# A change to a kernel

A Trainium2 kernel in raw Bass. Each change is traced through the code before it is run; then its result is given, and at the end why.

## The inputs

The reference program's inputs, by name, type and shape:

~~~text
L0_attn_x: float32 [4, 256, 256]
L0_attn_W_qkvz: float32 [12288, 256]
L0_attn_W_ba: float32 [64, 256]
L0_attn_conv_w: float32 [8192, 4]
L0_attn_dt_bias: float32 [32]
L0_attn_A_log: float32 [32]
L0_attn_norm_w: float32 [128]
L0_attn_W_out: float32 [256, 4096]
L0_ffn_sw1: float32 [2, 256, 176]
L0_ffn_sb1: float32 [2, 176]
L0_ffn_sw2: float32 [2, 176, 256]
L0_ffn_sb2: float32 [2, 256]
L0_ffn_rw1: float32 [32, 256, 176]
L0_ffn_rb1: float32 [32, 176]
L0_ffn_rw2: float32 [32, 176, 256]
L0_ffn_rb2: float32 [32, 256]
L0_ffn_router_w: float32 [256, 32]
L0_ffn_router_b: float32 [32]
~~~

## The kernel

This version passes the check below. Parts that the changes do not touch are left out, as marked.

~~~python
from contextlib import ExitStack
import numpy as np
import concourse.bass as bass
from concourse import mybir
F32 = mybir.dt.float32
F16 = mybir.dt.float16
U8 = mybir.dt.uint8
ALU = mybir.AluOpType
ACT = mybir.ActivationFunctionType
AX = mybir.AxisListType.X
P = 128
B, S, D = 4, 256, 256
# ... lines 13 to 16 left out
TOK = B * S
# ... lines 18 to 52 left out
TABLE = [
    ("y0", 1, 2, 2), ("ss", 0, 0, 2), ("acc", 0, 3, 3), ("end", 20, None, 3), ("g", 1, 2, 2), ("lo", 1, None, 1), ("y1", 1, 2, 2),
    ("ln", 0, 0, 2), ("n16", 0, 0, 1), ("weights", 1, None, 1), ("rr", 1, 2, 2), ("kk", 0, 1, 1), ("rex", 0, 0, 2),
    ("evict", 17, None, 1), ("y2", 1, 2, 2), ("ht", 0, 0, 2), ("kk", 1, 1, 1), ("eye", 1, 2, 1), ("fill", 0, None, 0), ("exp", 0, 1, 1),
    ("mask", 0, 1, 1), ("rest", 0, None, 0), ("nt", 0, 1, 1), ("cross", 0, 1, 1), ("cw", 0, None, 0), ("at", 0, 0, 1), ("o", 0, 1, 2),
    ("evict", 0, None, 0), ("n16", 0, 1, 1), ("at", 1, 0, 1), ("tap", 0, None, 0), ("vn", 1, 2, 2), ("w", 0, 0, 1), ("tap", 1, None, 0),
    ("sqr", 0, 1, 2), ("end", 32, None, 2), ("fill", 1, None, 0), ("hth", 0, 0, 2), ("t", 0, 0, 1), ("hsum", 0, 1, 2),
    ("rest", 1, None, 0), ("cap", 0, 2, 1), ("tap", 2, None, 0), ("x", 1, 0, 1), ("u", 0, 0, 1), ("xe", 1, 0, 1), ("fill", 2, None, 0),
    ("qx", 0, 0, 1), ("evict", 1, None, 0), ("hz", 0, 1, 2), ("w", 1, 0, 1), ("htl", 0, 0, 2), ("t", 1, 0, 1), ("rest", 2, None, 0),
    ("tap", 3, None, 0), ("at", 0, 1, 1), ("x", 2, 0, 1), ("ss", 0, 1, 2), ("xe", 2, 0, 1), ("u", 1, 0, 1), ("qx", 1, 0, 1),
    ("exb", 0, 1, 1), ("tap", 4, None, 0), ("w", 2, 0, 1), ("ln", 0, 1, 2), ("at", 1, 1, 1), ("row", 0, 2, 1), ("proj", 0, 0, 2),
    ("t", 2, 0, 1), ("nl", 0, 0, 1), ("rex", 0, 1, 2), ("tap", 5, None, 0), ("evict", 2, None, 0), ("kk", 0, 2, 1), ("u", 2, 0, 1),
    ("cap", 1, 2, 1), ("acc", 0, 0, 2), ("exp", 0, 2, 1), ("x", 3, 0, 1), ("ht", 0, 1, 2), ("kk", 1, 2, 1), ("fill", 3, None, 0),
    ("tap", 6, None, 0), ("hth", 0, 1, 2), ("xe", 3, 0, 1), ("rest", 3, None, 0), ("mask", 0, 2, 1), ("htl", 0, 1, 2),
    ("tap", 7, None, 0), ("w", 3, 0, 1), ("cross", 0, 2, 1), ("evict", 3, None, 0), ("o", 0, 2, 2), ("t", 3, 0, 1), ("nl", 0, 1, 1),
    ("cap", 0, 3, 1), ("tap", 8, None, 0), ("cap", 1, 3, 1), ("u", 3, 0, 1), ("x", 4, 0, 1), ("sqr", 0, 2, 2), ("proj", 0, 1, 2),
    ("nt", 0, 2, 1), ("xe", 4, 0, 1), ("hsum", 0, 2, 2), ("hz", 0, 2, 2), ("exb", 0, 2, 1), ("n16", 0, 2, 1), ("w", 4, 0, 1),
    ("tap", 9, None, 0), ("exp", 0, 3, 1), ("fill", 4, None, 0), ("qx", 0, 1, 1), ("t", 4, 0, 1), ("rest", 4, None, 0), ("nl", 0, 2, 1),
    ("tap", 10, None, 0), ("x", 5, 0, 1), ("ss", 0, 2, 2), ("u", 4, 0, 1), ("xe", 5, 0, 1), ("at", 0, 2, 1), ("evict", 4, None, 0),
    ("tap", 11, None, 0), ("w", 5, 0, 1), ("qx", 1, 1, 1), ("ln", 0, 2, 2), ("t", 5, 0, 1), ("fill", 5, None, 0), ("wo", 1, None, 1),
    ("tap", 12, None, 0), ("exb", 0, 3, 1), ("rest", 5, None, 0), ("rex", 0, 2, 2), ("end", 33, None, 2), ("row", 0, 0, 0),
    ("at", 1, 2, 1), ("row", 0, 3, 1), ("acc", 0, 1, 2), ("x", 6, 0, 1), ("kk", 0, 3, 1), ("wo", 2, None, 1), ("xe", 6, 0, 1),
    ("tap", 13, None, 0), ("evict", 5, None, 0), ("u", 5, 0, 1), ("kk", 1, 3, 1), ("qx", 0, 2, 1), ("owts", 0, None, 0),
    ("tap", 14, None, 0), ("mask", 0, 3, 1), ("fill", 6, None, 0), ("silu", 0, None, 0), ("tap", 15, None, 0), ("w", 6, 0, 1),
    ("at", 0, 3, 1), ("rest", 6, None, 0), ("u", 6, 0, 1), ("cross", 0, 3, 1), ("tap", 16, None, 0), ("y0", 0, 0, 1), ("o", 0, 3, 2),
    ("end", 34, None, 2), ("g", 0, 0, 1), ("sc", 0, None, 0), ("tap", 17, None, 0), ("evict", 6, None, 0), ("wo", 0, None, 0),
    ("nt", 0, 3, 1), ("y1", 0, 0, 1), ("tap", 18, None, 0), ("n16", 0, 3, 1), ("fill", 7, None, 0), ("sqr", 0, 3, 2), ("end", 0, None, 2),
    ("rr", 0, 0, 1), ("at", 1, 3, 1), ("silu", 1, None, 0), ("tap", 19, None, 0), ("w", 0, 2, 1), ("y2", 0, 0, 1), ("t", 0, 2, 1),
    ("rest", 7, None, 0), ("vn", 0, 0, 1), ("tap", 20, None, 0), ("x", 1, 2, 1), ("evict", 7, None, 0), ("v0s", 0, 0, 1), ("u", 0, 2, 1),
    ("fill", 8, None, 0), ("xe", 1, 2, 1), ("tap", 21, None, 0), ("cap", 0, 0, 0), ("w", 1, 2, 1), ("hsum", 0, 3, 2), ("end", 1, None, 2),
    ("end", 2, None, 2), ("silu", 2, None, 0), ("t", 1, 2, 1), ("p", 0, 0, 1), ("tap", 22, None, 0), ("eye", 0, 0, 0), ("cap", 1, 0, 0),
    ("x", 2, 2, 1), ("rest", 8, None, 0), ("u", 1, 2, 1), ("xe", 2, 2, 1), ("tap", 23, None, 0), ("sq", 0, None, 0), ("cap", 0, 1, 0),
    ("w", 2, 2, 1), ("hz", 0, 3, 2), ("end", 3, None, 2), ("end", 4, None, 2), ("fill", 9, None, 0), ("t", 2, 2, 1),
    ("evict", 8, None, 0), ("rest", 9, None, 0), ("silu", 3, None, 0), ("ht", 0, 2, 2), ("x", 3, 2, 1), ("fill", 10, None, 0),
    ("u", 2, 2, 1), ("xe", 3, 2, 1), ("rest", 10, None, 0), ("r1h", 0, 0, 1), ("evict", 9, None, 0), ("w", 3, 2, 1), ("hth", 0, 2, 2),
    ("end", 35, None, 2), ("t", 3, 2, 1), ("fill", 11, None, 0), ("evict", 10, None, 0), ("htl", 0, 2, 2), ("end", 36, None, 2),
    ("u", 3, 2, 1), ("y0", 1, 0, 1), ("cap", 1, 1, 0), ("x", 4, 2, 1), ("rest", 11, None, 0), ("xe", 4, 2, 1), ("qx", 1, 2, 1),
    ("fill", 14, None, 0), ("g", 1, 0, 1), ("w", 4, 2, 1), ("nl", 0, 3, 1), ("evict", 11, None, 0), ("t", 4, 2, 1), ("y1", 1, 0, 1),
    ("hi", 0, None, 0), ("u", 4, 2, 1), ("qx", 0, 3, 1), ("evict", 14, None, 0), ("x", 5, 2, 1), ("fill", 12, None, 0), ("rr", 1, 0, 1),
    ("xe", 5, 2, 1), ("lo", 0, None, 0), ("y2", 1, 0, 1), ("w", 5, 2, 1), ("eye", 1, 0, 0), ("t", 5, 2, 1), ("ss", 0, 3, 2),
    ("u", 5, 2, 1), ("evict", 12, None, 0), ("x", 6, 2, 1), ("fill", 13, None, 0), ("xe", 6, 2, 1), ("vn", 1, 0, 1), ("w", 6, 2, 1),
    ("fill", 15, None, 0), ("evict", 13, None, 0), ("u", 6, 2, 1), ("eye", 0, 2, 0), ("nexp", 0, None, 0), ("y0", 0, 2, 1),
    ("proj", 0, 2, 2), ("end", 40, None, 1), ("qx", 1, 3, 1), ("g", 0, 2, 1), ("nmul", 0, None, 0), ("qsq", 0, None, 0), ("ln", 0, 3, 2),
    ("end", 5, None, 2), ("end", 6, None, 2), ("end", 7, None, 2), ("end", 8, None, 2), ("y1", 0, 2, 1), ("exb", 0, 0, 0),
    ("evict", 15, None, 0), ("acc", 0, 2, 2), ("row", 0, 1, 0), ("kk", 0, 0, 0), ("exp", 0, 0, 0), ("rr", 0, 2, 1), ("kk", 1, 0, 0),
    ("rex", 0, 3, 2), ("end", 9, None, 2), ("y2", 0, 2, 1), ("mask", 0, 0, 0), ("fill", 16, None, 0), ("vn", 0, 2, 1),
    ("end", 30, None, 1), ("fill", 17, None, 0), ("ht", 0, 3, 2), ("cross", 0, 0, 0), ("v0s", 0, 2, 1), ("o", 0, 0, 1), ("hth", 0, 3, 2),
    ("evict", 16, None, 0), ("htl", 0, 3, 2), ("end", 10, None, 2), ("p", 0, 2, 1), ("sqr", 0, 0, 1), ("hi", 1, None, 0), ("hz", 0, 0, 1),
    ("hsum", 0, 0, 1), ("proj", 0, 3, 2), ("end", 11, None, 2), ("end", 12, None, 2), ("end", 37, None, 2), ("end", 38, None, 2),
    ("r1h", 0, 2, 1), ("end", 31, None, 1), ("nt", 0, 0, 0),
# ... lines 103 to 105 left out
def sequence():
    for n in range(-4, HQK + 4):
        for what, k, b, lag in TABLE:
# ... lines 109 to 113 left out
            if what == "end" and g != HQK - 1:
                continue
            if (-1 if what == "weights" else 0) <= g < HQK:
                yield what, k, (None, g)
            if g == 0 and what == "tap" and k % 3 == 2 and k // 3 < GATES:
                yield "gate", k // 3, (None, 0)
def shape_constants():
# ... lines 121 to 128 left out
    eye16 = np.broadcast_to(np.eye(P, dtype=np.float16)[:, None], (P, 5, P)).copy()
    eye16[:, 4] *= -1
# ... lines 131 to 136 left out
    return c32, eye16, lev
def build(nc, x, wqkvz, wba, convw, dtb, alog, normw, wout, wm, b1, b2, rw, rb, c32, eye16, lev, gsc, rowsc, out):
    ctx = ExitStack()
    with ctx:
        def sb(name, shape, dt=F32):
            return ctx.enter_context(nc.sbuf_tensor(name, shape, dt))
        def sem(name):
            return ctx.enter_context(nc.semaphore(name))
# ... lines 145 to 155 left out
        eye = sb("eye", [P, 5, P], F16)
# ... lines 157 to 172 left out
        wo = sb("wo", [P, 2, D])
        wohl = sb("wohl", [P, 2, 2, 2, D], F16)
        cw = sb("cw", [P, 2, 4, 4])
        sil = sb("sil", [P, 4, TOK])
        xn = sil[:, 0:2].rearrange("p a (t d) -> p (a t) d", d=D)
        sq = sb("sq", [P, TOK])
        rs = sq
        qsq = sb("qsq", [P, 2, TOK])
# ... lines 181 to 195 left out
        t16 = sb("t16", [P, 2, 8, P], F16)
        u16 = sb("u16", [P, 2, 8, P], F16)
# ... lines 198 to 210 left out
        hT = hz
        hthl = sb("hthl", [P, 2, 2, 2, 2, P], F16)
        wms = wt[:].rearrange("p k n -> p (k n)").rearrange("p (r n) -> p r n", r=WR)
        b1s = sb("b1s", [P, NK])
        b2s = sb("b2s", [NE, D])
        rws = sb("rws", [P, KT, NE - NSH])
        rbs = sb("rbs", [P, NE - NSH])
        hg = vtok[:].rearrange("p q t v d -> p (q t v d)")[:, 0:HR * 512].rearrange("p (r t) -> p r t", r=HR)
        hid = kq[:].rearrange("p q b k s -> p (q b k s)").bitcast(F16)[:, 0:HR * 2 * 512].rearrange(
            "p (r h t) -> p r h t", r=HR, h=2)
        gb = zs[:].rearrange("p q v t -> p (q v t)").rearrange("p (r t) -> p r t", r=GR)
        early = whl[:].rearrange("p h k n -> p (h k n)").rearrange("p (r h n) -> p r h n", r=WR, h=2)
        lent = [early[:, r] for r in range(WR)]
        for whole in (sq[:], kq[:, 1].rearrange("p b k s -> p (b k s)"), vtok[:, 1].rearrange("p t v d -> p (t v d)"),
                      qsq[:].rearrange("p q t -> p (q t)"), nt[:].rearrange("p q v c i -> p (q v c i)"),
                      kqm[:].rearrange("p q c k i -> p (q c k i)"), ex[:].rearrange("p q v c i -> p (q v c i)"),
                      grow[:].rearrange("p q v c i -> p (q v c i)")):
            size = whole.shape[1] // (2 * D)
            parts = whole.bitcast(F16).rearrange("p (r h n) -> p r h n", r=size, h=2)
            lent += [parts[:, r] for r in range(size)]
        ring = len(lent)
        assert ring == HLR + LENT
        late = sil[:, 3]
        lg, lrep, gates = (late[:, n * NT * NE:(n + 1) * NT * NE].rearrange("p (t e) -> p t e", t=NT) for n in range(3))
        m8 = late[:, 3 * NT * NE:3 * NT * NE + NT * 8].rearrange("p (t e) -> p t e", t=NT)
        red = late[:, 3 * NT * NE + NT * 8:3 * NT * NE + NT * 9]
        gTs = wohl[0:NE].rearrange("p q h v n -> p (q h v n)").bitcast(F32)
        gT = sil[0:NE, 2]
        s_const, s_w, s_mconst, s_out = map(sem, ("s_const", "s_w", "s_mconst", "s_out"))
        s_wload_odd = sem("s_wload_odd")
        s_ln, s_lna, s_tp, s_tpe, s_ba, s_gd, s_ga, s_gp = map(
            sem, ("s_ln", "s_lna", "s_tp", "s_tpe", "s_ba", "s_gd", "s_ga", "s_gp"))
        s_tpl, s_small, s_w1x, s_same = sem("s_tpl"), sem("s_small"), sem("s_w1x"), sem("s_same")
        s_cw, s_cst, s_xin = sem("s_cw"), sem("s_cst"), [sem(f"s_xin{half}") for half in range(2)]
        s_grow, s_growc, s_growst, s_gcol = map(sem, ("s_grow", "s_growc", "s_growst", "s_gcol"))
        s_lnb, s_cap, s_v16 = sem("s_lnb"), sem("s_cap"), sem("s_v16")
        s_exb, s_qx, s_v0s, s_hi, s_lo, s_ut, s_qsq, s_hsum = map(
            sem, ("s_exb", "s_qx", "s_v0s", "s_hi", "s_lo", "s_ut", "s_qsq", "s_hsum"))
        s_row = (sem("s_row"), sem("s_row_odd"))
        s_levm, s_wo, s_wo_odd = sem("s_levm"), sem("s_wo"), sem("s_wo_odd")
        s_apart = {e: sem(f"s_apart{n}") for n, e in enumerate((nc.vector.engine, nc.scalar.engine, nc.gpsimd.engine))}
        s_fill, s_empty, s_conv, s_silu, s_sq, s_rs, s_kq, s_sc, s_wos = map(
            sem, ("s_fill", "s_empty", "s_conv", "s_silu", "s_sq", "s_rs", "s_kq", "s_sc", "s_wos"))
        s_kk, s_mask, s_cross, s_exp, s_at, s_nt, s_n16, s_nl, s_tu = map(
            sem, ("s_kk", "s_mask", "s_cross", "s_exp", "s_at", "s_nt", "s_n16", "s_nl", "s_tu"))
        s_x, s_xev, s_wlm, s_wtm, s_tup, s_uup, s_r1h = map(
            sem, ("s_x", "s_xev", "s_wlm", "s_wtm", "s_tup", "s_uup", "s_r1h"))
        s_y, s_y0, s_a, s_r, s_vn, s_p, s_o, s_hsq, s_hz, s_ss, s_ln2, s_rr, s_ht, s_op, s_acc = map(
            sem, ("s_y", "s_y0", "s_a", "s_r", "s_vn", "s_p", "s_o", "s_hsq", "s_hz", "s_ss", "s_ln2",
                  "s_rr", "s_ht", "s_op", "s_acc"))
        s_hth, s_htl = sem("s_hth"), sem("s_htl")
        s_mh, s_mt, s_mr, s_hl, s_mo, s_b2 = map(sem, ("s_mh", "s_mt", "s_mr", "s_hl", "s_mo", "s_b2"))
        s_ed, s_ea, s_et, s_gst = ([sem(f"{name}{half}") for half in range(2)] for name in ("s_ed", "s_ea", "s_et", "s_gst"))
        s_wm = [sem(f"s_wm{n}") for n in range(WR)]
        s_gb = [sem(f"s_gb{n}") for n in range(GR)]
        block = ctx.enter_context(nc.Block())
        def grp(gg, off, per, n):
            v = per * off + n
            return v if gg is None else gg * (2 * per) + v
        def wait_g(eng, s, G, per, n):
            gg, off = G
            if gg is None and per * off + n <= 0:
                return
            eng.wait_ge(s, grp(gg, off, per, n))
        def wait_u(eng, s, U, per, n):
            (gg, off), b = U
            wait_g(eng, s, (gg, off), 4 * per, per * b + n)
        def wait_p(eng, s, U, per, n):
            (gg, off), b = U
            wait_g(eng, s, (gg, off), 2 * per, per * (b // 2) + n)
        def apart(eng):
            eng.sem_inc(s_apart[eng.engine], 1)
        def before(G, k):
            return (G[0], G[1] - k)
        def tile_experts(k):
            first = k * P
            while first < (k + 1) * P:
                e = min(first // DH, NE - 1)
                last = (k + 1) * P if e == NE - 1 else min((k + 1) * P, (e + 1) * DH)
                yield e, first - k * P, last - k * P
                first = last
        HALVES = ([(k, 0) for k in range(SKEW)]
# ... lines 293 to 314 left out
        def attention(engine_steps):
            for what, k, U in sequence():
                if what in engine_steps:
                    engine_steps[what](U, k)
# ... lines 319 to 330 left out
        def turn(U):
            return unit_index(U) // 2 % 2
# ... lines 333 to 335 left out
        def _(sp):
            for half in range(2):
                sp.dma_start(xs[:, 4 * half:4 * half + 4], x.rearrange("(h t p) d -> h p t d", p=P, h=2)[half]
                             ).then_inc(s_xin[half], 16)
            sp.dma_start(cst[:], c32).then_inc(s_cst, 16)
            sp.dma_start(wba_sb[:], wba.rearrange("(k p) n -> p k n", p=P)).then_inc(s_const, 16)
            sp.dma_start(wt[:], wqkvz[:, :, 0]).then_inc(s_w, 16)
            sp.dma_start(cw[:, 0], convw[:, 0]).then_inc(s_w, 16)
            sp.dma_start(eye[:], eye16).then_inc(s_const, 16)
            sp.dma_start(sq[:, 0:6 * P], lev.rearrange("p k i -> p (k i)")).then_inc(s_const, 16)
            sp.dma_start(dtb_sb[:], dtb.partition_broadcast(P)).then_inc(s_const, 16)
            sp.dma_start(alog_sb[:], alog.partition_broadcast(P)).then_inc(s_const, 16)
            sp.dma_start(nw_sb[:], normw).then_inc(s_const, 16)
            sp.dma_start(b1s[:], b1).then_inc(s_mconst, 16)
            sp.dma_start(b2s[:], b2).then_inc(s_mconst, 16)
            sp.dma_start(rws[:], rw.rearrange("(k p) n -> p k n", p=P)).then_inc(s_mconst, 16)
            sp.dma_start(rbs[:], rb.partition_broadcast(P)).then_inc(s_mconst, 16)
            def load_group(F):
                q = F[1] % 2
                f = group_index(F)
                s = s_w if q == 0 else s_wload_odd
                wait_g(sp, s_hi, before(F, 1), 2, 2)
                wait_g(sp, s_lo, before(F, 1), 2, 2)
                sp.dma_start(wt[:], wqkvz[:, :, bass.ds(f, 1), :].rearrange("p k o n -> p k (o n)")
                             ).then_inc(s, 16)
                wait_g(sp, s_conv, before(F, 2), TAPS, TAPS)
                sp.dma_start(cw[:, q], convw[:, bass.ds(f, 1)].rearrange("p o k c -> p (o k) c")).then_inc(s, 16)
            def load_out_weights(F, k):
                q, f = F[1] % 2, group_index(F)
                wait_g(sp, s_wos, before(F, 1), 3, 3)
                sp.dma_start(wo[:], wout[:, bass.ds(f, 1)].rearrange("p o v n -> p (o v) n")
                             ).then_inc(s_wo if q == 0 else s_wo_odd, 16)
            def load_row(U):
                (G, b), n = U, unit_index(U)
                wait_u(sp, s_cap, (G, b - 2), 4, 4)
                wait_u(sp, s_exb, (G, b - 2), 1, 1)
# ... lines 372 to 377 stand in the diff
                sp.wait_ge(s_growc, 1)
                sp.dma_start(rowsc.rearrange("(a p) i -> p a i", p=P), grows[:]).then_inc(s_growst, 16)
                sp.wait_ge(s_growst, 16)
                load_row(unit(0, 0))
                load_row(unit(0, 1))
            def next_row(U, k):
                n = unit_index(U)
                if 1 <= n < HQK * B - 1:
                    load_row(unit(0, n + 1))
            def next_weights(F, k):
                if F[1] + 2 < HQK:
                    load_group((None, F[1] + 2))
            def load_weights(k):
                if k >= WR:
                    sp.wait_ge(s_w1x, 3 * (k - WR) + 3)
                elif k == 0:
                    sp.wait_ge(s_hi, 2 * HQK)
                    sp.wait_ge(s_lo, 2 * HQK)
                sp.dma_start(wms[:, k % WR], wm[k]).then_inc(s_wm[k % WR], 16)
            def load_gates(n):
                k, half = HALVES[n]
                if n >= GR:
                    sp.wait_ge(s_mt, n - GR + 1)
                for e, r0, r1 in tile_experts(k):
                    sp.dma_start(gb[r0:r1, n % GR], gsc[e, half * 512:(half + 1) * 512].partition_broadcast(r1 - r0)
                                 ).then_inc(s_gb[n % GR], 16)
            def end(F, i):
                if 30 <= i < 40:
                    load_weights(i - 30)
                if i == 20:
                    sp.wait_ge(s_gst[0], 16)
# ... lines 409 to 415 stand in the diff
                if k - 5 < SKEW:
                    load_gates(k - 5)
            sp.wait_ge(s_gst[1], 16)
            for n in range(SKEW, 2 * NK):
                load_gates(n)
                k, half = HALVES[n]
                if half == 0 and k + 5 < NK:
                    load_weights(k + 5)
            for half in range(2):
                sp.wait_ge(s_ed[half], ED_ALL)
                sp.dma_start(out.rearrange("(h t p) d -> h p t d", p=P, h=2)[half], acc[:, 4 * half:4 * half + 4]).then_inc(s_out, 16)
            sp.wait_ge(s_out, 32)
        def wait_weights(eng, F):
            wait_load(eng, (s_w, s_wload_odd), F, 32)
        def wait_load(eng, by_parity, F, per):
            gg, off = F
            n = per * (off // 2 + 1)
            eng.wait_ge(by_parity[off % 2], n if gg is None else gg * per + n)
        @block.tensor
        def _(pe):
            pe.wait_ge(s_cst, 16)
            def split_product(dst, stationary, moving):
                terms = [(k, h, l) for k in range(2) for h, l in PARTS]
                for n, (k, h, l) in enumerate(terms):
                    mm = nc.tensor.matmul(dst, stationary(h, k), moving(l, k), start=(n == 0),
                                          stop=(n == len(terms) - 1))
                return mm
            def transpose_tokens(first, ready, ready_value):
                for n in range(4):
                    half, k = n // 2, n % 2
                    pe.wait_ge(ready, ready_value[half])
                    if n >= 2:
                        pe.wait_ge(s_tpl, first + n - 1)
# ... lines 449 to 454 left out
            def gate(F, k):
# ... lines 456 to 481 left out
            def fill(F, n):
# ... lines 483 to 486 left out
                if n < 12:
                    if n == 0:
                        wait_g(pe, s_lo, F, 2, 1)
                    projected(F, n, 0)
                    return
                if n < 14:
                    wait_g(pe, s_sq, F, 1, 1)
                    for part in range(2):
                        first = half * 512 + part * 256
                        mm = nc.tensor.matmul(dst[:, part * 256:(part + 1) * 256], ones, sq[:, first:first + 256],
# ... lines 497 to 503 left out
            def rest(F, n):
                if n == 0:
                    wait_g(pe, s_lo, F, 2, 2)
                projected(F, n, 1).then_inc(s_fill, 1)
            def kk(U, part):
                (G, b), q = U, U[0][1] % 2
                if part == 1:
                    if unit_index(U) <= LATER:
                        wait_u(pe, s_mask, (G, b - 1), 1, 1)
                    wait_u(pe, s_acc, (G, b - LATER - 1), 1, 1)
                    nc.tensor.matmul(KB_BANK.rearrange("p (k c i) -> p k c i", k=2, c=2)[:, :, 0], kq[:, q, b, 0, P:S], kq[:, q, b, :, P:S],
                                     start=True, stop=True).then_inc(s_kk, 1)
# ... lines 516 to 522 left out
                if unit_index(U) <= BEHIND:
                    wait_u(pe, s_mask, (G, b - 1), 1, 1)
                    wait_u(pe, s_cross, (G, b - 1), 1, 1)
# ... lines 526 to 529 left out
                mm.then_inc(s_kk, 1)
            def x(U, n):
                N, T = n16[:, turn(U)], t16[:, turn(U)]
# ... lines 533 to 537 left out
            def w(U, n):
                (G, b), N, Ut, X = U, n16[:, turn(U)], u16[:, turn(U)], x16[:]
                if n == 0:
                    wait_u(pe, s_n16, (G, b + 1), 1, 1)
                    wait_p(pe, s_xev, (G, b - 2), 6, 6)
                    wait_p(pe, s_uup, (G, b - 2), 7, 7)
                    for m in range(8):
                        nc.tensor.matmul(X_BANK[:, m * 64:(m + 1) * 64], N[:, m], halves(eye[:], 0)[:, 4, :, 0],
                                         start=True, stop=True)
                    mm = nc.tensor.matmul(packed(WT_BANK, 0), eye[:, 4], halves(N, 0)[:, :, :, 1], start=True, stop=True)
# ... lines 548 to 562 left out
                mm.then_inc(s_wtm, 1)
            FOUR = [(two, v) for two in range(2) for v in range(2)]
            def y0_(U, c):
# ... lines 566 to 573 left out
                for n, (two, v) in enumerate(FOUR):
                    rhs = v16[:, q, b + two, v] if c == 0 else r1h[:, two, v]
                    mm = nc.tensor.matmul(Y_BANK[:, n * P:(n + 1) * P], u16[:, turn(U), 4 * two + 2 * v + c], rhs,
                                          start=True, stop=True)
                mm.then_inc(s_y, 1)
            def y1_(U, c):
                G, b = U
                wait_p(pe, s_y0, U, 2, c + 1)
                wait_u(pe, s_nl, (G, b + 1), 1, 1)
# ... lines 583 to 585 left out
                nc.tensor.matmul(R_BANK[:, :], eye[:, 0], guess, start=(c == 0), stop=False, skip_group_check=True)
                for n, (two, v) in enumerate(FOUR):
                    for part in (n16, nl16):
                        mm = nc.tensor.matmul(R_BANK[:, n * P:(n + 1) * P], part[:, turn(U), 4 * two + 2 * v + c], y0[:, two, v],
                                              start=False, stop=(part is nl16), skip_group_check=True)
                mm.then_inc(s_a, 1)
                nc.tensor.matmul(Y_BANK[:, :], eye[:, 0], guess, start=True, stop=False, skip_group_check=True)
            def y2_(U, c):
                wait_p(pe, s_r, U, 2, c + 1)
                for n, (two, v) in enumerate(FOUR):
                    mm = nc.tensor.matmul(Y_BANK[:, n * P:(n + 1) * P], u16[:, turn(U), 4 * two + 2 * v + c], rr[:, two, v],
                                          start=False, stop=True, skip_group_check=True)
                mm.then_inc(s_y, 1)
            def p(U, _):
                G, b = U
                wait_u(pe, s_qx, (G, b + 1), 2, 2)
                wait_p(pe, s_v0s, U, 1, 1)
                wait_p(pe, s_r, U, 2, 1)
                for n, (two, v) in enumerate(FOUR):
                    mm = nc.tensor.matmul(R_BANK[:, n * P:(n + 1) * P], qx[:, nth((G, b + two)), v, 0], v0s[:, turn(U), two, v],
                                          start=(n == 0), stop=False, skip_group_check=True)
                mm.then_inc(s_p, 1)
            def o(U, _):
                G, b = U
                wait_p(pe, s_vn, U, 2, 2)
                wait_u(pe, s_at, U, 2, 2)
                wait_u(pe, s_qx, U, 2, 2)
                if unit_index(U) + BEHIND < HQK * B:
                    wait_u(pe, s_mask, (G, b + BEHIND), 1, 1)
                    wait_u(pe, s_cross, (G, b + BEHIND), 1, 1)
                else:
                    wait_u(pe, s_ln2, (G, b - 1), 1, 1)
                for v in range(2):
                    for c in range(2):
                        dst = KQ_BANK[:, (2 * v + c) * P:(2 * v + c + 1) * P]
                        mm = nc.tensor.matmul(dst, vn[:, turn(U), b % 2, v, c], at[:, nth(U), v, c],
                                              start=(v == 0 and c == 0), stop=(c == 0), skip_group_check=True)
                        if c == 1:
                            mm = nc.tensor.matmul(dst, v0s[:, turn(U), b % 2, v], qx[:, nth(U), v, 1], start=False, stop=True,
                                                  skip_group_check=True)
                mm.then_inc(s_o, 1)
            def ss(U, _):
                G, b = U
                wait_u(pe, s_hsum, U, 1, 1)
# ... lines 630 to 633 left out
            def proj(U, _):
                (G, b), q = U, U[0][1] % 2
                wait_u(pe, s_acc, (G, b - 1), 1, 1)
                if unit_index(U) + LATER < HQK * B:
                    wait_u(pe, s_mask, (G, b + LATER), 1, 1)
# ... lines 639 to 673 left out
            def end(F, i):
                end_of(0, i)
            attention({"gate": gate, "fill": fill, "rest": rest, "kk": kk, "x": x, "w": w, "y0": y0_, "y1": y1_, "y2": y2_, "p": p,
                       "o": o, "ss": ss, "proj": proj, "end": end})
# ... lines 678 to 720 left out
        def _(act):
# ... lines 722 to 741 left out
            def gate(F, k):
# ... lines 743 to 761 left out
            def evict(F, n):
# ... lines 763 to 767 left out
                if n < 8:
# ... lines 769 to 776 left out
                    ins = nc.scalar.activation(sil[:, i, half * 512:(half + 1) * 512], src[:, :], ACT.Copy,
                                               scale=cw[:, q, i, 3:4])
# ... lines 779 to 787 left out
                else:
                    wait_g(act, s_r, before(F, 2), 4, 4)
                    t = 2 * (n - 14)
                    wait_g(act, s_y, before(F, 2), 8, 8)
# ... lines 792 to 794 left out
            def high_weights(F, k):
                F = following(F)
                if F is not None:
                    wait_weights(act, F)
                    wait_g(act, s_fill, before(F, 1), FILLS, PROJECTED)
                    nc.scalar.mul(whl[:, 0, k], wt[:, k], SPLIT).then_inc(s_hi, 1)
            def silu(F, i):
# ... lines 802 to 805 left out
                else:
                    q = F[1] % 2
                    wait_g(act, s_kk, before(F, 2), 8, 8)
                    wait_g(act, s_qsq, before(F, 2), 1, 1)
# ... lines 810 to 815 left out
            def cap(U, v):
# ... lines 817 to 819 left out
                wait_u(act, s_nt, (G, b - 2), 1, 1)
                wait_u(act, s_at, (G, b - 2), 2, 2)
# ... lines 822 to 825 left out
            def row_factors(U, _):
# ... lines 827 to 829 left out
                wait_u(act, s_qx, (G, b - 2), 2, 2)
                nc.scalar.activation(exb[:, w], grow[:, w, :, 1], ACT.Exp).then_inc(s_exb, 1)
            def factors(U, _):
# ... lines 833 to 835 left out
                nc.scalar.activation(exw, exw, ACT.Exp, scale=-1.0).then_inc(s_exp, 1)
            def cross_(U, _):
                (G, b), w = U, parity(U)
                wait_u(act, s_kk, U, 2, 1)
                wait_u(act, s_mask, U, 1, 1)
                wait_u(act, s_qx, (G, b - 2), 2, 2)
                nc.scalar.copy(cross[:, w], KQ_BANK[:, :].rearrange("p (k c i) -> p k c i", k=2, c=2)[:, :, 1]
                               ).then_inc(s_cross, 1)
            def high_n(U, _):
                G, b = U
                wait_u(act, s_nt, U, 1, 1)
                wait_p(act, s_a, (G, b - 4), 2, 2)
                nc.scalar.copy(n16[:, turn(U), 4 * (b % 2):4 * (b % 2) + 4].rearrange("p m i -> p (m i)"),
                               nt[:, parity(U)].rearrange("p v c i -> p (v c i)")).then_inc(s_n16, 1)
            def xe(U, n):
                G, b = U
                wait_p(act, s_x, U, 6, n)
                if n == 1:
                    wait_p(act, s_wtm, (G, b - 2), 6, 6)
                else:
                    wait_p(act, s_wtm, U, 6, n - 1)
# ... lines 857 to 862 left out
            def guess(U, c):
                G, b = U
                wait_p(act, s_y, U, 4, 2 * c + 1)
# ... lines 866 to 870 left out
            def solved(U, c):
                G, b = U
                wait_p(act, s_y, U, 4, 2 * c + 2)
                wait_u(act, s_o, (G, b - 3), 1, 1)
                nc.scalar.copy(vn[:, turn(U), :, :, c].rearrange("p b v d -> p (b v) d"),
# ... lines 876 to 930 left out
            def end(F, i):
                end_of(0, i)
            attention({"gate": gate, "evict": evict, "hi": high_weights, "silu": silu, "nexp": norm, "cap": cap, "exb": row_factors,
                       "exp": factors, "cross": cross_, "n16": high_n, "xe": xe, "g": guess, "vn": solved,
                       "sqr": squares, "ln": log_mean, "rex": inverse_root, "hth": high_output, "end": end})
# ... lines 936 to 953 left out
        def _(dve):
# ... lines 955 to 973 left out
            def split_small(weights, n, width):
                nc.vector.tensor_scalar(weights, weights, SPLIT, None, ALU.mult).then_inc(s_small, 1)
                dve.wait_ge(s_small, n + 1)
                nc.vector.tensor_copy(small_hl[:, 0, :, 0:width], weights).then_inc(s_small, 1)
                dve.wait_ge(s_small, n + 2)
                nc.vector.tensor_tensor(small_hl[:, 1, :, 0:width], weights, small_hl[:, 0, :, 0:width],
# ... lines 980 to 999 left out
            def gate(F, k):
                if k == 0:
# ... lines 1002 to 1004 left out
                    by_tile = dtb_sb[:].unsqueeze(1).to_broadcast([P, NT, HV])
# ... lines 1006 to 1010 left out
                elif k == 1:
# ... lines 1012 to 1017 left out
                    rate = alog_sb[:].unsqueeze(2).to_broadcast([P, HV, NT])
# ... lines 1019 to 1039 left out
            def tap(F, nj):
# ... lines 1041 to 1047 left out
                nc.vector.scalar_tensor_tensor(out=dst[:, :, late:S], in0=src[:, :, 0:S - late],
                                               scalar=cw[:, q, i, 3 - late:4 - late], in1=dst[:, :, late:S],
                                               op0=ALU.mult, op1=ALU.add).then_inc(s_conv, 1)
            def low_weights(F, k):
                F = following(F)
                if F is not None:
                    wait_g(dve, s_hi, F, 2, k + 1)
                    wait_g(dve, s_fill, before(F, 1), FILLS, PROJECTED)
                    nc.vector.scalar_tensor_tensor(out=whl[:, 1, k], in0=wt[:, k], scalar=SPLIT, in1=whl[:, 0, k],
                                                   op0=ALU.mult, op1=ALU.subtract).then_inc(s_lo, 1)
            def scalars(F, _):
                q, f = F[1] % 2, group_index(F)
                if F[1] == 0:
                    dve.wait_ge(s_gd, GD_SCAL)
                    dve.wait_ge(s_gcol, 1)
                wait_g(dve, s_v0s, before(F, 2), 2, 2)
                wait_g(dve, s_cap, before(F, 2), 16, 16)
                nc.vector.tensor_copy(sc[:, q], scal[:, :, bass.ds(f * 2, 2), :]).then_inc(s_sc, 1)
            def norm(F, _):
                q = F[1] % 2
                wait_g(dve, s_kk, before(F, 2), 8, 8)
                wait_g(dve, s_rs, F, 1, 1)
                nc.vector.tensor_tensor(kq[:, q, :, 0], sil[:, 2].rearrange("p (b s) -> p b s", b=B),
                                        rs[:, :].rearrange("p (b s) -> p b s", b=B), ALU.mult).then_inc(s_kq, 1)
            def mask(U, _):
                (G, b), w = U, parity(U)
                wait_u(dve, s_at, (G, b - 2), 2, 2)
                wait_u(dve, s_nt, (G, b - 2), 1, 1)
                wait_u(dve, s_kk, U, 2, 2)
                nc.vector.tensor_tensor(kqm[:, w], products[:, :].rearrange("p (c k h i) -> p c k h i", c=2, k=2, h=2)[:, :, :, 0],
                                        mask2.unsqueeze(1).to_broadcast([P, 2, 2, P]), ALU.mult).then_inc(s_mask, 1)
            def decayed(U, _):
                (G, b), w = U, parity(U)
                wait_u(dve, s_exp, U, 1, 1)
                wait_u(dve, s_mask, U, 1, 1)
                wait_u(dve, s_nl, (G, b - 2), 1, 1)
                wait_u(dve, s_n16, (G, b - 2), 1, 1)
                nc.vector.tensor_tensor(nt[:, w], ex[:, w],
                                        kqm[:, w, :, 0].unsqueeze(1).to_broadcast([P, 2, 2, P]), ALU.mult
                                        ).then_inc(s_nt, 1)
            def by4(k, n):
                return levm[:, k].rearrange("p (a c) -> p a c", c=1 << n).unsqueeze(1).to_broadcast(
                    [P, 8, 64 >> n, 1 << n])
# ... lines 1091 to 1097 stand in the diff
                                          ).then_inc(s_tup, 1)
            def u(U, n):
# ... lines 1100 to 1106 stand in the diff
                if n < 6:
                    nc.vector.copy_predicated(halves(Ut, n)[:, :, :, 1], by4(2 * n + 1, n), packed(WT_BANK, n)
                                              ).then_inc(s_uup, 1)
                else:
                    nc.vector.tensor_copy(Ut[0:64, :, 64:128], WT_BANK[0:64, :].rearrange("p (m c) -> p m c", m=8)
                                          ).then_inc(s_uup, 1)
            def values(U, c):
                (G, b), q = U, U[0][1] % 2
                return vtok[:, q].rearrange("p (b c) v d -> p b c v d", c=2)[:, b:b + 2, c]
            def residual(U, c):
                G, b = U
                wait_p(dve, s_a, U, 2, c + 1)
                if c == 0:
                    wait_p(dve, s_y, (G, b - 2), 4, 4)
                else:
                    wait_p(dve, s_y, U, 4, 2)
                nc.vector.tensor_tensor(rr[:], values(U, c), R_BANK[:, :].rearrange("p (b v d) -> p b v d", b=2, v=2),
                                        ALU.subtract).then_inc(s_r, 1)
            def right_side(U, _):
                G, b = U
                wait_p(dve, s_p, U, 1, 1)
                wait_p(dve, s_y, (G, b - 2), 4, 4)
                nc.vector.tensor_tensor(r1h[:], values(U, 1), R_BANK[:, :].rearrange("p (b v d) -> p b v d", b=2, v=2),
                                        ALU.subtract).then_inc(s_r1h, 1)
            def hz_(U, _):
                (G, b), q = U, U[0][1] % 2
                wait_u(dve, s_hsq, U, 1, 1)
                wait_u(dve, s_htl, (G, b - 2), 1, 1)
                wait_g(dve, s_empty, G, FILLS, max(RANK[n] for n in range(8, 12)) + 1)
                nc.vector.scalar_tensor_tensor(out=hz[:, parity(U)].rearrange("p (v s) -> p v s", v=2),
                                               in0=KQ_BANK[:, :].rearrange("p (v s) -> p v s", v=2), scalar=SPLIT_T,
                                               in1=zs[:, q, :, b * S:(b + 1) * S], op0=ALU.mult, op1=ALU.mult).then_inc(s_hz, 1)
            def ht_(U, _):
# ... lines 1140 to 1156 left out
            nc.vector.tensor_copy(levm[:].rearrange("p k i -> p (k i)"),
                                  sq[:, 0:6 * P]).then_inc(s_levm, 1)
# ... lines 1159 to 1161 left out
            def end_of(half, i):
# ... lines 1163 to 1217 left out
                elif i == 13:
                    score = lg[:, these, NPAD:]
                    dve.wait_ge(s_et[half], ET_SCORE)
                    step_end(nc.vector.scalar_tensor_tensor(
                        out=score, in0=FB[0][:, 0:128].rearrange("p (t e) -> p t e", t=4), scalar=UNSPLIT,
                        in1=rbs[:].unsqueeze(1).to_broadcast([P, 4, 32]), op0=ALU.mult, op1=ALU.add))
# ... lines 1224 to 1226 left out
                    step_end(nc.vector.tensor_tensor(score, score, red[:, these].unsqueeze(2).to_broadcast([P, 4, 32]), ALU.subtract))
# ... lines 1228 to 1240 left out
                elif i == 17:
# ... lines 1242 to 1249 left out
                    step_end(nc.vector.tensor_tensor(chosen, chosen, red[:, these].unsqueeze(2).to_broadcast([P, 4, 32]), ALU.mult))
# ... lines 1251 to 1271 left out
            def end(F, i):
                end_of(0, i)
            attention({"gate": gate, "tap": tap, "lo": low_weights, "sc": scalars, "nmul": norm, "mask": mask, "nt": decayed, "t": t,
                       "u": u, "rr": residual, "r1h": right_side, "hz": hz_, "ht": ht_,
                       "acc": acc_, "end": end})
# ... lines 1277 to 1314 left out
        def _(pool):
# ... lines 1316 to 1322 left out
            def scale_cw(F, _):
                q = F[1] % 2
                wait_weights(pool, F)
                apart(pool)
                nc.gpsimd.tensor_scalar(cw[:, q], cw[:, q], UNSPLIT, None, ALU.mult).then_inc(s_cw, 1)
            def out_weights(F, k):
                q = F[1] % 2
                if k == 0:
                    wait_load(pool, (s_wo, s_wo_odd), F, 16)
                    apart(pool)
                    nc.gpsimd.tensor_scalar(wo[:], wo[:], nw_sb[:, 0:1], SPLIT, ALU.mult, ALU.mult).then_inc(s_wos, 1)
                    return
                wait_g(pool, s_wos, F, 3, k)
                wait_g(pool, s_op, before(F, 2), 4, 4)
                if k == 1:
                    nc.gpsimd.tensor_copy(wohl[:, q, 0], wo[:]).then_inc(s_wos, 1)
                else:
                    nc.gpsimd.tensor_tensor(wohl[:, q, 1], wo[:], wohl[:, q, 0], ALU.subtract).then_inc(s_wos, 1)
            def low_output(U, _):
                G, b = U
                wait_u(pool, s_hth, U, 1, 1)
                wait_u(pool, s_op, (G, b - 2), 1, 1)
                nc.gpsimd.tensor_tensor(hthl[:, parity(U), 1].rearrange("p v c i -> p (v c i)"), hT[:, parity(U)],
                                        hthl[:, parity(U), 0].rearrange("p v c i -> p (v c i)"), ALU.subtract).then_inc(s_htl, 1)
            def square(F, _):
                wait_g(pool, s_silu, F, 4, 3)
                wait_g(pool, s_kq, before(F, 1), 1, 1)
                nc.gpsimd.tensor_tensor(sq[:, :], sil[:, 2], sil[:, 2], ALU.mult).then_inc(s_sq, 1)
            def square_q(F, _):
                q = F[1] % 2
                wait_g(pool, s_silu, F, 4, 4)
                wait_g(pool, s_hsum, before(F, 2), 4, 4)
                src = kq[:, q, :, 1]
                nc.gpsimd.tensor_tensor(qsq[:, q].rearrange("p (b s) -> p b s", b=B), src, src, ALU.mult).then_inc(s_qsq, 1)
            def square_sum(U, _):
                (G, b), q = U, U[0][1] % 2
                wait_g(pool, s_qsq, G, 1, 1)
                wait_u(pool, s_hsq, U, 1, 1)
# ... lines 1361 to 1377 stand in the diff
                wait_u(pool, s_n16, U, 1, 1)
                wait_p(pool, s_a, (G, b - 4), 2, 2)
                nc.gpsimd.tensor_tensor(nl16[:, turn(U), these], nt[:, parity(U)].rearrange("p v c i -> p (v c) i"),
                                        n16[:, turn(U), these], ALU.subtract).then_inc(s_nl, 1)
            def carried(U, _):
                (G, b), q = U, U[0][1] % 2
                wait_p(pool, s_vn, U, 2, 1)
                wait_u(pool, s_o, (G, b - 3), 1, 1)
                decay = sc[:, q, C_ELB].rearrange("p v (b c) -> p b v c", c=2)[:, b:b + 2, :, 0:1].to_broadcast([P, 2, 2, P])
                nc.gpsimd.tensor_tensor(v0s[:, turn(U)], vn[:, turn(U), :, :, 0], decay, ALU.mult).then_inc(s_v0s, 1)
            def attention_part(U, v):
                (G, b), w = U, parity(U)
                wait_u(pool, s_exp, U, 1, 1)
                wait_u(pool, s_mask, U, 1, 1)
                wait_u(pool, s_o, (G, b - AHEAD), 1, 1)
                nc.gpsimd.tensor_tensor(at[:, nth(U), v], kqm[:, w, :, 1], ex[:, w, v], ALU.mult).then_inc(s_at, 1)
            def carried_part(U, v):
                (G, b), w = U, parity(U)
                wait_u(pool, s_exb, U, 1, 1)
                wait_u(pool, s_cross, U, 1, 1)
                wait_u(pool, s_o, (G, b - AHEAD), 1, 1)
                nc.gpsimd.tensor_tensor(qx[:, nth(U), v], cross[:, w], exb[:, w, v].unsqueeze(1).to_broadcast([P, 2, P]),
                                        ALU.mult).then_inc(s_qx, 1)
            def split_weights(k):
                src, high, low = wms[:, k % WR], lent[k % ring][:, 0], lent[k % ring][:, 1]
                pool.wait_ge(s_wm[k % WR], 16 * (k // WR) + 16)
                if k == 0:
                    wait_g(pool, s_fill, (None, HQK - 1), FILLS, PROJECTED)
                if k == WR:
                    pool.wait_ge(s_kq, HQK)
                if k == HLR:
                    pool.wait_ge(s_kk, 2 * B * HQK)
                if k == EARLY:
                    pool.wait_ge(s_acc, B * HQK)
                if k >= ring:
                    pool.wait_ge(s_mo, PLACE[k - ring, 1] + 1)
                nc.gpsimd.tensor_scalar(src, src, SPLIT, 1.0, ALU.mult, ALU.mult).then_inc(s_w1x, 1)
                pool.wait_ge(s_w1x, 3 * k + 1)
                nc.gpsimd.tensor_copy(high, src).then_inc(s_w1x, 1)
                pool.wait_ge(s_w1x, 3 * k + 2)
                nc.gpsimd.tensor_tensor(low, src, high, ALU.subtract).then_inc(s_w1x, 1)
            def end(F, i):
                if i == 40:
                    pool.wait_ge(s_hz, B * (HQK - 1))
                    for n in range(SAME):
# ... lines 1423 to 1429 stand in the diff
def kernel(**inputs):
    import concourse.bacc as bacc
    from concourse.bass_utils import run_bass_kernel_spmd
    a = {k: np.asarray(v) for k, v in inputs.items()}
    at = lambda n: a["L0_attn_" + n]
    ff = lambda n: a["L0_ffn_" + n]
    both = lambda n: np.concatenate([ff("s" + n), ff("r" + n)], axis=0)
    c32, eye16, lev = shape_constants()
    wba = at("W_ba").reshape(HQK, 2, 2, D).transpose(1, 0, 2, 3).reshape(2 * HV, D).T
    cw = at("conv_w")
    cq, ck, cv = (c.reshape(HQK, -1, HD, 4) for c in (cw[:2048], cw[2048:4096], cw[4096:]))
    convw = np.concatenate([cv, ck, cq], axis=1).transpose(2, 0, 1, 3)
    wm = np.zeros((NK, P, 4, P), np.float32)
    w1 = np.zeros((D, NK * P), np.float32)
    w1[:, :NH] = both("w1").transpose(1, 0, 2).reshape(D, NH)
    wm[:, :, 0:2] = w1.reshape(KT, P, NK, P).transpose(2, 1, 0, 3)
    w2 = np.zeros((NK * P, D), np.float32)
    w2[:NH] = both("w2").reshape(NH, D)
    wm[:, :, 2:4] = w2.reshape(NK, P, 2, P)
    wm = wm.reshape(NK, P, 4 * P)
    b1 = np.zeros((NK * P,), np.float32)
    b1[:NH] = both("b1").reshape(NH)
    b1 = b1.reshape(NK, P).T
    feeds = {
        "x": at("x").reshape(TOK, D),
        "wqkvz": at("W_qkvz").T.reshape(KT, P, HQK, GW).transpose(1, 0, 2, 3),
        "wba": wba,
        "convw": convw,
        "dtb": at("dt_bias"),
        "alog": at("A_log"),
        "normw": at("norm_w").reshape(P, 1),
        "wout": at("W_out").reshape(D, HQK, 2, HD).transpose(3, 1, 2, 0),
        "wm": wm,
# ... lines 1463 to 1467 left out
        "eye16": eye16,
# ... lines 1469 to 1483 left out
~~~

## The check

Each version is built for the chip and then run in the instruction-level simulator with its race detector on. The run must end, and the outputs must be finite and agree with the reference within bounds. A version can fail by a data race, a semaphore race, a deadlock, NaN or inf, wrong values, a read of memory that it has not written, or a refusal by the build. The simulator fills memory that was never written with NaN and refuses most reads of bytes that still belong to an earlier tile.

## Change 1, to the kernel above

~~~diff
--- before.py
+++ after.py
@@ -372,6 +372,15 @@
                 sp.dma_start(grow[:, n % 2].rearrange("p v c i -> p v (c i)"),
                              rowsc.rearrange("(g v t) i -> g v (t i)", v=2, t=NT)[G[1], :, b * S:(b + 1) * S]
                              .partition_broadcast(P)).then_inc(s_row[n % 2], 16)
+            def start_inverse(U, which):
+                G, b = U
+                whole = eye16[:, 0:4].unsqueeze(1).to_broadcast([P, 2, 4, P])
+                if which == 0:
+                    wait_p(sp, s_wtm, (G, b - 4), 6, 6)
+                    sp.dma_start(t16[:, turn(U)].rearrange("p (b m) i -> p b m i", b=2), whole).then_inc(s_tu, 16)
+                else:
+                    wait_p(sp, s_y, (G, b - 4), 4, 4)
+                    sp.dma_start(u16[:, turn(U)].rearrange("p (b m) i -> p b m i", b=2), whole).then_inc(s_ut, 16)
             def gate(F, k):
                 if k < GATES - 1:
                     return
@@ -409,7 +418,7 @@
                     sp.wait_ge(s_hz, B * (HQK - 1))
                     for n in range(SAME, GR // 2):
                         load_gates(n)
-            attention({"gate": gate, "row": next_row, "weights": next_weights, "owts": load_out_weights, "end": end})
+            attention({"gate": gate, "row": next_row, "weights": next_weights, "owts": load_out_weights, "eye": start_inverse, "end": end})
             sp.wait_ge(s_hz, B * HQK)
             for k in range(EARLY, SKEW + 5):
                 load_weights(k)
@@ -1091,7 +1100,7 @@
             def t(U, n):
                 wait_p(dve, s_wlm, U, 6, n + 1)
                 if n == 0:
-                    wait_p(dve, s_tu, U, 1, 1)
+                    wait_p(dve, s_tu, U, 16, 16)
                 else:
                     wait_p(dve, s_tup, U, 6, n)
                 nc.vector.copy_predicated(halves(t16[:, turn(U)], n)[:, :, :, 0], by4(2 * n, n), packed(X_BANK, n)
@@ -1100,7 +1109,7 @@
                 Ut = u16[:, turn(U)]
                 if n == 0:
                     wait_p(dve, s_wlm, U, 6, 1)
-                    wait_p(dve, s_ut, U, 1, 1)
+                    wait_p(dve, s_ut, U, 16, 16)
                 else:
                     wait_p(dve, s_wtm, U, 6, n)
                     wait_p(dve, s_uup, U, 7, n)
@@ -1361,17 +1370,6 @@
                 h = hsq[:, parity(U)].rearrange("p (v s) -> p v s", v=2)
                 nc.gpsimd.tensor_tensor(h, h, qsq[:, q, b * S:(b + 1) * S].unsqueeze(1).to_broadcast([P, 2, S]), ALU.add
                                         ).then_inc(s_hsum, 1)
-            def start_inverse(U, which):
-                G, b = U
-                whole = eye[:, 0:4].unsqueeze(1).to_broadcast([P, 2, 4, P])
-                if which == 0:
-                    wait_p(pool, s_wtm, (G, b - 4), 6, 6)
-                    apart(pool)
-                    nc.gpsimd.tensor_copy(t16[:, turn(U)].rearrange("p (b m) i -> p b m i", b=2), whole).then_inc(s_tu, 1)
-                else:
-                    wait_p(pool, s_y, (G, b - 4), 4, 4)
-                    apart(pool)
-                    nc.gpsimd.tensor_copy(u16[:, turn(U)].rearrange("p (b m) i -> p b m i", b=2), whole).then_inc(s_ut, 1)
             def low_n(U, _):
                 G, b = U
                 these = slice(4 * (b % 2), 4 * (b % 2) + 4)
@@ -1423,7 +1421,7 @@
                         nc.gpsimd.memset(gb[:, n], GATED / NSH).then_inc(s_same, 1)
                 elif i >= 30:
                     split_weights(i - 30)
-            attention({"cw": scale_cw, "wo": out_weights, "htl": low_output, "sq": square, "qsq": square_q, "hsum": square_sum, "eye": start_inverse, "nl": low_n,
+            attention({"cw": scale_cw, "wo": out_weights, "htl": low_output, "sq": square, "qsq": square_q, "hsum": square_sum, "nl": low_n,
                        "v0s": carried, "at": attention_part, "qx": carried_part, "end": end})
             for k in range(EARLY, NK):
                 split_weights(k)
~~~

### Trace

1. The diff by hunk.
 - Hunk 1 adds `start_inverse` on the SP queue. It is a DMA from DRAM `eye16[:, 0:4]`, broadcast over 2, into `t16[:, turn(U)]` or `u16[:, turn(U)]`, incrementing `s_tu` or `s_ut` by 16.
 - Hunk 2 adds `"eye": start_inverse` to SP's `attention`.
 - Hunk 3: `t` waits `wait_p(dve, s_tu, U, 16, 16)` instead of 1, 1.
 - Hunk 4: `u` waits `wait_p(dve, s_ut, U, 16, 16)` instead of 1, 1.
 - Hunk 5 removes Pool's `start_inverse` (two `tensor_copy` of SBUF `eye`, two `apart`, two waits).
 - Hunk 6 removes "eye" from Pool's dictionary.

2. Operands. `eye16` is the DRAM argument that `sp.dma_start(eye[:], eye16)` already copies. It is built as [P, 5, P] fp16, so `[:, 0:4]` is [P, 4, P], and with the broadcast [P, 2, 4, P]. The destination `t16[:, turn(U)]` is [P, 8, P] in F16, split as b=2, m=4, the same shape. The dtypes match, so nothing is cast, which the Trainium skill's DMA page would reserve for the GpSimd queue. The source repeats and the destination names each element once, which that page allows. Partition is dim 0 on both sides. The innermost dimension as written is 128 fp16 = 256 bytes. Legal operands.

3. Is the source written before it is read? It is a DRAM input filled by the host through `feeds`, and no printed line writes it. The SBUF copy `eye` is still loaded for the PE. Closed.

4. Counts. `wait_p(..., per=16, n=16)` gives `wait_g(..., 32, 16*(b//2)+16)`. For group 0: pair b=0 waits for 16, pair b=2 for 32. For group 1: 48 and 64. For a middle group 5: 176 and 192. For the last, HQK-1: 32*(HQK-1)+16 and 32*HQK. The table has `("eye", 0, 0, 0)` and `("eye", 0, 2, 0)`, so two `s_tu` DMAs per group, 32 in total. `s_ut` has `("eye", 1, 0, 0)` and `("eye", 1, 2, 1)`, also 32 per group. The totals agree, so no wait asks for a value that never comes.

5. Can SP stop for ever on a new wait? The `s_ut` DMA for b=2 of group g stands in trip g+1 and waits for `s_y` of (g-1, b=2), produced by `("y2", 1, 2, 2)`, also in trip g+1, earlier in the table. The one for b=0 of group g stands in trip g and waits for `s_y` of (g-1, b=0), produced by `("y2", 1, 0, 1)` earlier in that trip. The `s_tu` DMA for b=0 waits for `s_wtm` of (g-1, b=0), from `w` b=0 lag 1; its last part `("w", 6, 0, 1)` stands before `("eye", 0, 0, 0)`. For b=2, `("w", 6, 2, 1)` stands before `("eye", 0, 2, 0)`. Every new wait points back in the common sequence, so no cycle appears.

6. Is a buffer overwritten while still in use? `turn(U)` is `unit_index(U) // 2 % 2`, so pairs alternate between slots 0 and 1. The DMA for pair j waits for `s_wtm` of pair j-2 complete (6 of 6), or for `s_y` of pair j-2 at 4 of 4. The latter follows `y2_`, which reads `u16`. These conditions are those of the removed Pool copies. The full read list of `t16` in `x` is left out, so nothing more is claimed there.

7. Does the single `s_tu` tell pair j's DMA from pair j+1's? By the Trainium skill's DMA page, a DMA's 16 increments come from engines that finish independently. Two DMAs in flight on one semaphore can fill each other's count, and one queue does not order completions. The question is whether DMA j+1 can be issued before DMA j has landed.
 - Group 0, b=0: `wait_p(sp, s_wtm, (G, -4), 6, 6)` computes 12*0 + 6*(-2) + 6 = -6, so `wait_g` returns with no wait. The DMA is issued, target count 16.
 - Group 0, b=2: (G, -2) gives 6*(-1) + 6 = 0, again no wait. The DMA is issued, target count 32.
 - SP steps between `("eye", 0, 0, 0)` and `("eye", 0, 2, 0)` in the table: `("eye", 1, 0, 0)` is the only entry SP handles, as `weights`, `owts` and all `row` entries stand outside that stretch. Its wait on `s_y` is 8*0 + 4*(-2) + 4 = -4, none. An SP `gate` step also comes only from `tap` entries at k = 2, 5, 8 and so on. The last taps in that stretch, 22 and 23, could give a `gate` with k = 7. SP's gate returns for k below `GATES - 1`, and its body concerns the gate rows; the printed `s_growc`, `s_growst` and row DMAs do not wait on `s_tu`.
 - The reader: `t` for (0, b=0) is lag 1, so it stands in the next trip, after both DMAs. It waits for `s_tu >= 16`.
 With both in flight, the value 16 can be reached by, say, 9 increments of the first and 7 of the second. Then `copy_predicated` into `t16` slot 0 may run while seven engines of the first DMA still have data to write.

8. Do later trips close this? For group g, the b=2 DMA waits for `s_wtm` of (g-1, b=2). That `w` belongs to the earlier pair and does not need the DMA of (g, b=0). The first `t` of (g, b=0) comes in trip g+1, after both issues. So the overlap of two DMAs recurs in every group, and no wait on SP tests `s_tu`.

9. `s_ut` likewise. For group 0, b=2: 4*(-1) + 4 = 0, no wait. `u` of (0, b=0) waits for 16 at `("u", 0, 0, 1)`, and `("eye", 1, 2, 1)` stands earlier in the same trip. For later groups the wait is for `s_y` of (g-1, b=2), which does not need the (g, b=0) DMA. The same mixing is open. Other DMA streams here that run ahead use one semaphore per parity (`s_w` and `s_wload_odd`, `s_row`, `s_wo` and `s_wo_odd`); these two do not.

10. Removed neighbours. Pool's two `apart` calls increment only Pool's own `s_apart` entry, and no printed line waits on an absolute value of it. Minor.

11. Weighing. Shapes, totals, slot reuse and progress hold. The fault is that waits at 16*(j+1) on `s_tu` and `s_ut` can be met by increments of two DMAs that nothing orders. It exists from group 0 on any schedule, because both issues have no wait between them. The same gap implies unordered accesses to `t16`, but the ambiguous wait is what the code creates first. A semaphore race is the forecast.

Verdict before the run: it fails with a semaphore race (chance of passing: 5 in 100).

### Result

The version failed with a semaphore race.

~~~text
SemaphoreRace: DVE (I-19314) waits for semaphore $161 s_tu >= 16, which can be met by SP (I-77) (incremented it to 16) and also by SP (I-79) (incremented it to 32): on hardware the wait may pass after either.
~~~

## Trying a fix

Step 7 found this, and step 9 its twin on `s_ut`. SP's I-77 and I-79 are the first two `t16` DMAs, raising `s_tu` to 16 and 32; DVE's I-19314 waits for 16. Each `turn` needs its own semaphore, so its reuse waits order the increments.

~~~diff
--- before.py
+++ after.py
@@ -260,4 +260,5 @@
                   "s_rr", "s_ht", "s_op", "s_acc"))
         s_hth, s_htl = sem("s_hth"), sem("s_htl")
+        s_tu, s_ut = (s_tu, sem("s_tu_odd")), (s_ut, sem("s_ut_odd"))
         s_mh, s_mt, s_mr, s_hl, s_mo, s_b2 = map(sem, ("s_mh", "s_mt", "s_mr", "s_hl", "s_mo", "s_b2"))
         s_ed, s_ea, s_et, s_gst = ([sem(f"{name}{half}") for half in range(2)] for name in ("s_ed", "s_ea", "s_et", "s_gst"))
@@ -378,8 +379,8 @@
                 if which == 0:
                     wait_p(sp, s_wtm, (G, b - 4), 6, 6)
-                    sp.dma_start(t16[:, turn(U)].rearrange("p (b m) i -> p b m i", b=2), whole).then_inc(s_tu, 16)
+                    sp.dma_start(t16[:, turn(U)].rearrange("p (b m) i -> p b m i", b=2), whole).then_inc(s_tu[turn(U)], 16)
                 else:
                     wait_p(sp, s_y, (G, b - 4), 4, 4)
-                    sp.dma_start(u16[:, turn(U)].rearrange("p (b m) i -> p b m i", b=2), whole).then_inc(s_ut, 16)
+                    sp.dma_start(u16[:, turn(U)].rearrange("p (b m) i -> p b m i", b=2), whole).then_inc(s_ut[turn(U)], 16)
             def gate(F, k):
                 if k < GATES - 1:
@@ -1101,5 +1102,5 @@
                 wait_p(dve, s_wlm, U, 6, n + 1)
                 if n == 0:
-                    wait_p(dve, s_tu, U, 16, 16)
+                    wait_g(dve, s_tu[turn(U)], U[0], 16, 16)
                 else:
                     wait_p(dve, s_tup, U, 6, n)
@@ -1110,5 +1111,5 @@
                 if n == 0:
                     wait_p(dve, s_wlm, U, 6, 1)
-                    wait_p(dve, s_ut, U, 16, 16)
+                    wait_g(dve, s_ut[turn(U)], U[0], 16, 16)
                 else:
                     wait_p(dve, s_wtm, U, 6, n)
~~~

Each slot is filled once per group, so `wait_g` asks for 16*(g+1) on its own semaphore. The next DMA of that slot waits for `s_wtm` or `s_y` of the pair that used it, and those follow DVE's wait through `s_tup` or `s_uup`. Thus only one DMA per semaphore is outstanding. Two more semaphores are needed, and the total is partly left out. A hidden loss of ordering once given by Pool is the remaining risk; a pass is likely. Chance of passing: 88 in 100.

The patched version passed the check.

The pass confirms that one semaphore per slot removes the race on `s_tu`. The same split of `s_ut` was not run alone, and the patched version was not run on a chip. It cures the fault. SP gains no wait, so the two DMAs of a group may still overlap; the price is two more semaphores. That PE's work follows DVE's waits through `s_tup` and `s_uup` rests partly on left-out lines.

## Why change 1 failed

The rule is on the Trainium skill's DMA page: the 16 increments of one DMA come from engines that finish independently, so a wait for 16 proves that the first DMA landed only where a later DMA's increments on the same semaphore cannot stand in for missing ones; a wait for the full count of both proves both. Before the change, each Pool `tensor_copy` added a single 1 on completion, so no count could mix parts of two copies. A chip could read stale bytes too: the page reports stale reads from such sharing in one test program on trn2.

The trace in hindsight. The forecast was right, and steps 7 and 8 decided it. Two asides in step 7 are false but harmless. "is the only entry SP handles": the table also has `end` entries there, among them ("end", 35, None, 2), which run only for the last group, in a trip that has no `eye` 0 entry of a real group. "The last taps in that stretch, 22 and 23": tap 22 stands just before ("eye", 0, 0, 0), so only tap 23 lies inside. Whether that gives a gate step rests on `GATES`, left out. In step 11, "both issues have no wait between them" is false for `s_ut`: ("row", 0, 1, 0) stands between the two issues of group 0 and makes SP wait on `s_cap` and `s_exb`. It is harmless, since neither wait shows that the first DMA into `u16` has landed. Step 6 left the readers of `t16` open, and the pass of the patched version supports that slot reuse only in the simulator. The message confirms `s_tu`; the same gap on `s_ut` in step 9 was not run alone, though the patch splits it too.

To carry over. When a copy on a compute engine becomes a DMA, check whether the next DMA on the same semaphore can be issued before a wait has proved the earlier one landed, while some wait asks for the earlier one's count alone; scaling the counts from 1 to 16 does not separate them.
